# A change to a kernel

A Trainium2 kernel in Tile for eight cores. Each change is traced through the code before it is run; then its result is given, and at the end why.

## The inputs

From the reference program:

~~~python
kernel_name = 'mk_cond_seq_d1_seqx_r2_dfc1d5'
~~~

The reference program's inputs, by name, type and shape, before any split over the cores:

~~~text
x: bfloat16 [64, 128, 1024]
cond_2048: bfloat16 [64, 1024]
L0_cond_W_ada: bfloat16 [2048, 1024]
L0_cond_b_ada: bfloat16 [2048]
L0_cond_Wq: bfloat16 [1024, 1024]
L0_cond_Wkd: bfloat16 [256, 1024]
L0_cond_Wku: bfloat16 [256, 256]
L0_cond_Wvu: bfloat16 [256, 256]
L0_cond_Wo: bfloat16 [1024, 1024]
~~~

## The kernel

This version passes the check below.

~~~python
import numpy as np
import ml_dtypes
import concourse.bass as bass
from concourse import mybir
from concourse.libnrt import PhysicalAddress, get_dma_mask_from_physical, logical_to_physical_core_id
BF = mybir.dt.bfloat16
F32 = mybir.dt.float32
ACT = mybir.ActivationFunctionType
ALU = mybir.AluOpType
AX = mybir.AxisListType.X
GROUPS = [list(range(8))]
NB = 8
U = 2
EPS = 1e-05
def input_shard_spec():
    c8 = ("core_a", "core_b", "hbm")
    return {
        "x": (c8, None, None),
        "L0_cond_W_ada": (c8, None),
        "L0_cond_b_ada": (c8,),
        "L0_cond_Wq": (None, c8),
        "L0_cond_Wkd": (None, c8),
        "L0_cond_Wo": (c8, None),
    }
def _tables():
    bf = ml_dtypes.bfloat16
    freqs = 1.0 / np.float32(10000.0) ** (np.arange(0, 64, 2, dtype=np.float32) / np.float32(64))
    ang = np.arange(128, dtype=np.float32)[None, :] * freqs[:, None]
    cos = np.tile(np.cos(ang), (4, 1)).astype(bf)
    sin = np.tile(np.sin(ang), (4, 1)).astype(bf)
    neg = np.zeros((128, 4, 128), np.float32)
    for p in range(128):
        if p % 32 < 4:
            neg[p, p % 32, :] = -1.0
    return np.concatenate(
        [np.eye(128, dtype=np.float32).astype(bf), cos, sin, neg.reshape(128, 512).astype(bf)], axis=1
    )
def route(lg, node4):
    me = logical_to_physical_core_id(lg, node4, trn_type="TRN2")
    to = logical_to_physical_core_id(lg - lg % 8, node4, trn_type="TRN2")
    pa = PhysicalAddress.from_phys(to)
    return get_dma_mask_from_physical(me, to), pa.pnc, pa.rid
def kernel(tc, ins, outs):
    nc = tc.nc
    x, cond = ins["x"], ins["cond_2048"]
    w_ada, b_ada = ins["L0_cond_W_ada"], ins["L0_cond_b_ada"]
    wq, wkd = ins["L0_cond_Wq"], ins["L0_cond_Wkd"]
    wku, wvu, wo = ins["L0_cond_Wku"], ins["L0_cond_Wvu"], ins["L0_cond_Wo"]
    out = outs[0]
    tab_d = nc.inline_tensor(_tables())
    with (
        tc.sbuf_pool(name="const", bufs=1) as cp,
        tc.sbuf_pool(name="work", bufs=2) as wp,
        tc.tile_pool(name="psQ", bufs=1, space=bass.MemoryType.PSUM) as psQ,
        tc.tile_pool(name="psO", bufs=1, space=bass.MemoryType.PSUM) as psO,
        tc.tile_pool(name="dram", bufs=1, space=bass.MemoryType.DRAM) as dp,
    ):
        sp_cm = tc.sbuf_pool(name="stage", bufs=1)
        sp = sp_cm.__enter__()
        rank0 = nc.sync.partition_id() == 0
        def bank(pool, tag):
            return lambda shape, dt=F32: pool.tile(shape, dt, name=tag, tag=tag)
        q0, q1, o0, o1 = bank(psQ, "q0"), bank(psQ, "q1"), bank(psO, "o0"), bank(psO, "o1")
        flip = dict(q=0, o=0)
        def qmm(shape, dt=F32):
            flip["q"] ^= 1
            return (q1, q0)[flip["q"]](shape, dt)
        def omm(shape, dt=F32):
            flip["o"] ^= 1
            return (o1, o0)[flip["o"]](shape, dt)
        psP_cm = tc.tile_pool(name="psP", bufs=4, space=bass.MemoryType.PSUM)
        psP = psP_cm.__enter__()
        def pmm(shape, dt=F32):
            return psP.tile(shape, dt, name="pp", tag="pp")
        def smm(shape, dt=F32):
            return psS.tile(shape, dt, name="S", tag="S")
        tab = cp.tile([128, 896], BF, name="tab")
        ident_t = cp.tile([128, 128], BF, name="ident")
        ident = ident_t[:]
        negsel = tab[:, 256:768].rearrange("p (j s) -> p j s", j=4)
        ones = cp.tile([128, 64], BF, name="ones")
        epst = cp.tile([128, 1], F32, name="epst")
        cond_s = sp.tile([128, 512], BF, name="cond_s")
        ada_s = sp.tile([128, 2, 1024], BF, name="ada_s")
        b_s = sp.tile([1, 256], BF, name="b_s")
        wq_s = sp.tile([128, 8, 128], BF, name="wq_s")
        wq_mine = [sp.tile([128, n], BF, name=f"wq_mine{i}") for i, n in enumerate((256, 256, 512))]
        wkd_s = sp.tile([128, 2, 128], BF, name="wkd_s")
        wkd_mine = sp.tile([128, 256], BF, name="wkd_mine")
        wku_s = sp.tile([128, 2, 256], BF, name="wku_s")
        wvu_s = sp.tile([128, 2, 256], BF, name="wvu_s")
        wo_s = sp.tile([128, 1024], BF, name="wo_s")
        xs = [cp.tile([128, 1024], BF, name=f"x{b}") for b in range(NB)]
        zw = cp.tile([128, 128], BF, name="zw")
        nc.vector.memset(zw[:], 0.0)
        nc.scalar.dma_start(out=ident, in_=tab_d[:, 0:128])
        nc.sync.dma_start(out=cond_s[:], in_=cond[:, :].rearrange("b (h k) -> (b h) k", h=2))
        nc.sync.dma_start(out=ada_s[:, 0], in_=w_ada[0:128, :])
        nc.scalar.dma_start(out=ada_s[:, 1], in_=w_ada[128:256, :])
        nc.scalar.preload_act_table_set("natural_log_exp_and_others")
        nc.sync.dma_start(out=b_s[:], in_=b_ada[:].rearrange("(o k) -> o k", o=1))
        nc.sync.dma_start(out=xs[0][:], in_=x[0, :, :])
        nc.sync.dma_start(out=wq_s[:], in_=wq[:, :].rearrange("(p r) k -> p r k", r=8))
        nc.sync.dma_start(out=wkd_s[:], in_=wkd[:, :].rearrange("(p r) k -> p r k", r=2))
        nc.sync.dma_start(out=xs[1][:], in_=x[1, :, :])
        nc.sync.dma_start(out=wku_s[:], in_=wku[:, :].rearrange("(r p) k -> p r k", p=128))
        nc.sync.dma_start(out=wvu_s[:], in_=wvu[:, :].rearrange("(r p) k -> p r k", p=128))
        nc.gpsimd.memset(ones[:], 1.0)
        nc.gpsimd.memset(epst[:], EPS)
        mtz = []
        for i in range(2):
            z = cp.tile([128, 128], BF, name=f"mtz{i}")
            nc.gpsimd.memset(z[:], 0.0)
            mtz.append(z)
        man = tc.manual_schedule(engines={mybir.EngineType.PE, mybir.EngineType.DVE, mybir.EngineType.Activation})
        man.__enter__()
        def tp8(dst, src):
            for kc in range(8):
                nc.tensor.transpose(dst[:, kc * 128 : kc * 128 + 128], src[:, kc * 128 : kc * 128 + 128], ident)
        condT = sp.tile([128, 8, 64], BF, name="condT")
        adaT = [sp.tile([128, 8, 128], BF, name=f"adaT{r}") for r in range(2)]
        warm_ps = pmm([128, 512])
        def warm(n):
            for i in range(n):
                nc.tensor.matmul(warm_ps[:, 0:128], lhsT=zw[:], rhs=zw[:], start=True, stop=True)
        warm(24)
        t = pmm([128, 1024], BF)
        for kk in range(4):
            nc.tensor.transpose(t[:, kk * 128 : kk * 128 + 128], cond_s[:, kk * 128 : kk * 128 + 128], ident)
        nc.vector.tensor_copy(
            condT[:].rearrange("p (h k) b -> p k b h", h=2), t[:, 0:512].rearrange("p (k b h) -> p k b h", k=4, h=2)
        )
        pr = pmm([128, 512])
        for r in range(2):
            for hh in range(2):
                t = (pmm if r == 0 else omm)([128, 1024], BF)
                for kk in range(4):
                    kc = hh * 4 + kk
                    nc.tensor.transpose(t[:, kk * 128 : kk * 128 + 128], ada_s[:, r, kc * 128 : kc * 128 + 128], ident)
                dst = adaT[r][:, hh * 4 : hh * 4 + 4, :]
                tv = t[:, 0:512].rearrange("p (k o) -> p k o", k=4)
                if hh == 0:
                    nc.scalar.copy(dst, tv)
                elif r == 0:
                    nc.vector.tensor_copy(dst, tv)
                else:
                    for i in (0, 2):
                        nc.vector.tensor_copy(dst[:, i : i + 2], tv[:, i : i + 2])
        for r in range(2):
            o = pr[:, r * 64 : r * 64 + 64]
            nc.tensor.matmul(o, lhsT=b_s[:, r * 128 : r * 128 + 128], rhs=ones[0:1, 0:64], start=True, stop=False)
            for kc in range(8):
                nc.tensor.matmul(o, lhsT=adaT[r][:, kc, :], rhs=condT[:, kc, :], start=False, stop=(kc == 7))
        proj = cp.tile([128, 8, 2, 8], F32, name="proj")
        mod = cp.tile([128, 8, 2, 8], F32, name="mod")
        nc.scalar.copy(proj[:].rearrange("p s r b -> p r s b"), pr[:, 0:128].rearrange("p (r s b) -> p r s b", r=2, s=8))
        wkt = pmm([128, 512])
        for r in range(2):
            nc.tensor.matmul(
                wkt[:, 0:256].rearrange("p (o r) -> p o r", r=2)[:, :, r], lhsT=wkd_s[:, r, :], rhs=ident, start=True, stop=True
            )
        wqt = [pmm([128, 512]), qmm([128, 512])]
        idv = ident.rearrange("p (g jf a) -> p g jf a", g=4, jf=8)
        for r in range(8):
            for h in range(2):
                ov = wqt[h][:].rearrange("p (jf g a r) -> p g jf a r", jf=4, g=4, a=4)
                nc.tensor.matmul(ov[:, :, :, :, r], lhsT=wq_s[:, r, :], rhs=idv[:, :, 4 * h : 4 * h + 4, :], start=True, stop=True)
        xhs, hTs, Q, B, lnt = {}, {}, {}, {}, {}
        def bn_half(b, s, end=True):
            if s == 0:
                st = wp.tile([128, 2, 6], F32, name="st", bufs=3)
                mv = wp.tile([128, 2], F32, name="mv", bufs=3)
                rs = wp.tile([128, 1], F32, name="rs", bufs=3)
                lnt[b] = mv, rs, st
            mv, rs, st = lnt[b]
            nc.vector.bn_stats(st[:, s, :], xs[b][:, s * 512 : s * 512 + 512])
            return bn_end(b) if s == 1 and end else None
        def bn_end(b):
            mv, rs, st = lnt[b]
            return nc.vector.bn_aggr(mv[:], st[:])
        def bn(b):
            bn_half(b, 0)
            return bn_half(b, 1)
        def rstd(b):
            mv, rs, _ = lnt[b]
            nc.scalar.activation(rs[:], mv[:, 1:2], ACT.Ln, bias=epst[:])
            nc.scalar.activation(rs[:], rs[:], ACT.Exp, scale=-0.5)
        def xhat(b):
            mv, rs, _ = lnt.pop(b)
            xh = xhs[b] = wp.tile([128, 1024], BF, name="xh", bufs=3)
            nc.vector.tensor_scalar(xh[:], xs[b][:], mv[:, 0:1], rs[:], op0=ALU.subtract, op1=ALU.mult)
        nc.scalar.copy(wkd_mine[:], wkt[:, 0:256])
        bn(0)
        nc.scalar.copy(wq_mine[0][:], wqt[0][:, 0:256])
        rstd(0)
        nc.scalar.copy(wq_mine[1][:], wqt[0][:, 256:512])
        gate = nc.scalar.copy(wq_mine[2][:], wqt[1][:])
        modw = mod[:].rearrange("p s r b -> p s (r b)")
        wqT = [cp.tile([128, 8, n, 128], BF, name=f"wqT{i}") for i, n in enumerate((2, 2, 4))]
        wkdT = cp.tile([128, 8, 256], BF, name="wkdT")
        gat = [(wkdT[:], wkd_mine)] + [(w[:].rearrange("p r c m -> p r (c m)"), m) for w, m in zip(wqT, wq_mine)]
        with tc.collective(replica_groups=GROUPS, shared_outs=[modw] + [d for d, _ in gat], sems=5) as cc:
            inc = cc.remote_dma_broadcast_einops(
                modw, proj[:].rearrange("p s r b -> p s (r b)"), remote_sem=cc.sems[0], rearrange="R P S F -> S P R F"
            )
            incs = [
                cc.remote_dma_broadcast_einops(d, m[:], remote_sem=cc.sems[1 + h], repeat="R p f -> S p R f")
                for h, (d, m) in enumerate(gat)
            ]
            cc.wait_inc(cc.sems[0], inc, acquire=[modw])
            for h, (d, _) in enumerate(gat):
                cc.wait_inc(cc.sems[1 + h], incs[h], acquire=[d])
        def late_load(out, in_, after):
            ld = nc.sync.dma_start(out=out, in_=in_)
            tc.add_manual_dep(
                ld.ins, after.ins.name,
                mybir.DependencyInfo(mybir.DependencyClass.Sync, mybir.DependencyReason.DATA), reason="exchange first",
            )
        warm(8)
        late_load(tab[:, 0:256], tab_d[:, 128:384], gate)
        late_load(xs[2][:], x[2, :, :], gate)
        late_load(wo_s[:], wo[:, :], gate)
        late_load(tab[:, 256:768], tab_d[:, 384:896], gate)
        for b in range(3, NB):
            late_load(xs[b][:], x[b, :, :], gate)
        wkuT = cp.tile([128, 2, 2, 4, 32], BF, name="wkuT")
        wvuT = cp.tile([128, 2, 256], BF, name="wvuT")
        woT = cp.tile([128, 8, 8, 128], BF, name="woT")
        modf = mod[:].rearrange("p R r b -> p (R r) b")
        modA = cp.tile([128, 8, 8], F32, name="modA")
        modB = modf[:, 8:16, :]
        def wkv_prep():
            t = pmm([128, 1024], BF)[:]
            for r in range(2):
                for c in range(2):
                    lo = (c * 2 + r) * 128
                    nc.tensor.transpose(t[:, lo : lo + 128], wku_s[:, r, c * 128 : c * 128 + 128], ident)
                    nc.tensor.transpose(t[:, 512 + lo : 640 + lo], wvu_s[:, r, c * 128 : c * 128 + 128], ident)
            def evac():
                for c in range(2):
                    nc.scalar.copy(
                        wkuT[:, c].rearrange("p f g i -> p g f i"),
                        t[:, c * 256 : c * 256 + 256].rearrange("p (g f i) -> p g f i", g=4, f=2),
                    )
                nc.scalar.copy(wvuT[:], t[:, 512:1024].rearrange("p (c o) -> p c o", c=2))
            return evac
        wo_mine = sp.tile([128, 8, 128], BF, name="wo_mine")
        wop = sp.tile([128, 8, 4, 32], BF, name="wop")
        def wo_perm():
            wv = wo_s[:].rearrange("p (g j f i) -> p f j g i", g=4, j=4, f=2)
            for f in range(2):
                nc.gpsimd.tensor_copy(wop[:, f * 4 : f * 4 + 4], wv[:, f])
        def wo_gather():
            t = omm([128, 1024], BF)
            tp8(t, wop[:].rearrange("p c g i -> p (c g i)"))
            nc.scalar.copy(wo_mine[:], t[:].rearrange("p (c n) -> p c n", c=8))
            dst = woT[:].rearrange("p r c n -> p r (c n)")
            with tc.collective(replica_groups=GROUPS, shared_outs=[dst], sems=1) as cc:
                inc = cc.remote_dma_broadcast_einops(
                    dst, wo_mine[:].rearrange("p c n -> p (c n)"), remote_sem=cc.sems[0], repeat="R p f -> S p R f"
                )
                cc.wait_inc(cc.sems[0], inc, acquire=[dst])
        def tr_pe1(b, mk):
            hTs[b] = wp.tile([128, 8, 128], BF, name="hT")
            t = mk([128, 1024], BF)
            tp8(t, xhs[b][:])
            return t
        def tr_mod1(b, t):
            for kc in range(8):
                nc.scalar.activation(
                    hTs[b][:, kc, :], t[:, kc * 128 : kc * 128 + 128], ACT.Identity,
                    scale=modA[:, kc, b : b + 1], bias=modB[:, kc, b : b + 1],
                )
        def tr(b, mk=qmm):
            tr_mod1(b, tr_pe1(b, mk))
        def tr_pe(b, mk, cut=4):
            hTs[b] = wp.tile([128, 8, 128], BF, name="hT")
            ts = [mk([128, 1024], BF), mk([128, 1024], BF)]
            for kc in range(8):
                i, k = (0, kc) if kc < cut else (1, kc - cut)
                nc.tensor.transpose(ts[i][:, k * 128 : k * 128 + 128], xhs[b][:, kc * 128 : kc * 128 + 128], ident)
            return ts
        def tr_mod(b, ts, cut=4):
            for kc in range(8):
                i, k = (0, kc) if kc < cut else (1, kc - cut)
                src, dst = ts[i][:, k * 128 : k * 128 + 128], hTs[b][:, kc, :]
                if i == 0:
                    nc.vector.tensor_scalar(dst, src, modA[:, kc, b : b + 1], modB[:, kc, b : b + 1], op0=ALU.mult, op1=ALU.add)
                else:
                    nc.scalar.activation(dst, src, ACT.Identity, scale=modA[:, kc, b : b + 1], bias=modB[:, kc, b : b + 1])
        def q_mm(b, h, jj, mk=qmm):
            alloc(b)
            if jj == 0:
                qps[b, h] = mk([128, 512])
            w = wqT[jj] if h == 0 else wqT[2][:, :, 2 * jj : 2 * jj + 2]
            for f in range(2):
                c0 = (f * 2 + jj) * 128
                for kc in range(8):
                    nc.tensor.matmul(
                        qps[b, h][:, c0 : c0 + 128], lhsT=w[:, kc, f, :], rhs=hTs[b][:, kc, :], start=(kc == 0), stop=(kc == 7)
                    )
            if jj == 1:
                nc.scalar.copy(Q[b]["q"][:, :, 2 * h : 2 * h + 2, :], qps.pop((b, h))[:].rearrange("p (f j t) -> p f j t", f=2, j=2))
        qps = {}
        def q_j(b, h, mk=qmm):
            q_mm(b, h, 0, mk), q_mm(b, h, 1)
        def kd(b, mk):
            alloc(b)
            ps = mk([128, 512])
            for r in range(2):
                for kc in range(8):
                    nc.tensor.matmul(
                        ps[:, r * 128 : r * 128 + 128], lhsT=wkdT[:, kc, r * 128 : r * 128 + 128],
                        rhs=hTs[b][:, kc, :], start=(kc == 0), stop=(kc == 7),
                    )
            nc.scalar.copy(Q[b]["ckv"][:], ps[:, 0:256].rearrange("p (r t) -> p r t", r=2))
        def alloc(b):
            if b in Q:
                return
            Q[b] = dict(
                q=wp.tile([128, 2, 5, 128], BF, name="q_s", bufs=3),
                ckv=wp.tile([128, 2, 128], BF, name="ckv"),
                v=wp.tile([128, 256], BF, name="v_s", bufs=3),
                c=wp.tile([128, 2, 5, 128], BF, name="cq", bufs=3),
                s=wp.tile([128, 2, 5, 128], BF, name="sq", bufs=3),
                r=wp.tile([128, 2, 5, 128], BF, name="qr", bufs=3),
            )
        def kv(b, mk=qmm):
            ckv = Q[b]["ckv"]
            ps = mk([128, 512])
            for f in range(2):
                for c in range(2):
                    nc.tensor.matmul(
                        ps[:, f * 128 : f * 128 + 128], lhsT=wkuT[:, c, f].rearrange("p g i -> p (g i)"),
                        rhs=ckv[:, c, :], start=(c == 0), stop=(c == 1),
                    )
            for c in range(2):
                nc.tensor.matmul(ps[:, 256:512], lhsT=ckv[:, c, :], rhs=wvuT[:, c, :], start=(c == 0), stop=(c == 1))
            nc.scalar.copy(Q[b]["q"][:, :, 4, :], ps[:, 0:256].rearrange("p (f t) -> p f t", f=2))
            nc.scalar.copy(Q[b]["v"][:], ps[:, 256:512])
        def rope(b, lo, hi):
            q, c, s_, r = (Q[b][k][:, :, lo:hi] for k in "qcsr")
            cosb = tab[:, 0:128].unsqueeze(1).unsqueeze(1).to_broadcast([128, 2, hi - lo, 128])
            sinb = tab[:, 128:256].unsqueeze(1).unsqueeze(1).to_broadcast([128, 2, hi - lo, 128])
            nc.vector.tensor_tensor(c, q, cosb, op=ALU.mult)
            nc.vector.tensor_tensor(s_, q, sinb, op=ALU.mult)
            nc.vector.tensor_tensor(r[:, 0], c[:, 0], s_[:, 1], op=ALU.subtract)
            nc.vector.tensor_tensor(r[:, 1], c[:, 1], s_[:, 0], op=ALU.add)
        def sc(b):
            qr = Q[b]["r"]
            S = smm([128, 4, 4, 128])
            for j in range(4):
                for f in range(2):
                    for g in range(4):
                        p = slice(32 * g, 32 * g + 32)
                        nc.tensor.matmul(
                            S[:, g, j, :], lhsT=qr[p, f, j, :], rhs=qr[p, f, 4, :],
                            start=(f == 0), stop=(f == 1), tile_position=(32 * g, 0),
                        )
            mz = mtz[b % 2]
            nc.vector.reduce_max(mz[:].rearrange("p (g j) -> p g j", g=4)[:, :, 0:4], S[:], axis=AX)
        def mtr(b, mk):
            t = mk([128, 1024], BF)
            nc.tensor.transpose(t[:, 0:128], mtz[b % 2][:], ident)
            mT = B[b, "m"] = wp.tile([128, 128], BF, name="mT")
            nc.vector.tensor_copy(mT[:], t[:, 0:128])
        def stx(b):
            qr, mT = Q[b]["r"], B[b, "m"]
            ST = smm([128, 4, 4, 128])
            for f in range(2):
                for g in range(4):
                    p = slice(32 * g, 32 * g + 32)
                    nc.tensor.matmul(
                        ST[:, g].rearrange("p j t -> p (j t)"), lhsT=qr[p, f, 4, :],
                        rhs=qr[p, f, 0:4, :].rearrange("p j t -> p (j t)"),
                        start=(f == 0), stop=(f == 1), tile_position=(32 * g, 0),
                    )
            for j in range(4):
                for g in range(4):
                    p = slice(32 * g, 32 * g + 32)
                    nc.tensor.matmul(
                        ST[:, g, j, :], lhsT=negsel[p, j, :], rhs=mT[p, :],
                        start=False, stop=(j == 3), tile_position=(32 * g, 0), skip_group_check=True,
                    )
            P = B[b, "P"] = wp.tile([128, 4, 512], BF, name="P")
            STf = ST[:].rearrange("p g j t -> p g (j t)")
            for cs in (slice(0, 256), slice(256, 512)) if b == NB - 1 else (slice(0, 512),):
                nc.scalar.activation(P[:, :, cs], STf[:, :, cs], ACT.Exp, scale=0.125)
        def pv(b):
            v_s, P = Q[b]["v"], B[b, "P"]
            sums = smm([128, 4, 512])[:, 0] if b == NB - 2 else o0([128, 512])[:]
            for g in range(4):
                nc.tensor.matmul(
                    sums[32 * g : 32 * g + 32], lhsT=ones[:, 0:32], rhs=P[:, g, :],
                    start=True, stop=True, tile_position=(0, 32 * g),
                )
            Ys = [mk([128, 512])[:] for mk in (q0, q1)]
            for dh in range(2):
                for g in range(4):
                    nc.tensor.matmul(
                        Ys[dh][32 * g : 32 * g + 32, :], lhsT=v_s[:, g * 64 + dh * 32 : g * 64 + dh * 32 + 32],
                        rhs=P[:, g, :], start=True, stop=True, tile_position=(0, 32 * g),
                    )
            lns = wp.tile([128, 512], F32, name="lns")
            nc.scalar.activation(lns[:], sums, ACT.Ln)
            nc.scalar.activation(lns[:], lns[:], ACT.Exp, scale=-1.0)
            yT = B[b, "y"] = wp.tile([128, 2, 4, 128], BF, name="yT", bufs=3)
            for dh in range(2):
                nc.vector.tensor_tensor(yT[:, dh].rearrange("p j t -> p (j t)"), Ys[dh], lns[:], op=ALU.mult)
        def pv_half(b, h):
            v_s, P = Q[b]["v"], B[b, "P"]
            if h == 0:
                B[b, "y"] = wp.tile([128, 2, 4, 128], BF, name="yT", bufs=3)
                B[b, "l"] = wp.tile([128, 512], F32, name="lns")
                sm, Y = q0([128, 512])[:, 0:256], q1([128, 512])
                y0, y1 = Y[:, 0:256], Y[:, 256:512]
            else:
                sm, Y = o1([128, 512])[:, 0:256], smm([128, 4, 512])
                y0, y1 = Y[:, 0, 0:256], Y[:, 1, 0:256]
            cs = slice(256 * h, 256 * h + 256)
            for dst, lh in ((sm, lambda g: ones[:, 0:32]), (y0, lambda g: v_s[:, g * 64 : g * 64 + 32]), (y1, lambda g: v_s[:, g * 64 + 32 : g * 64 + 64])):
                for g in range(4):
                    nc.tensor.matmul(
                        dst[32 * g : 32 * g + 32, :], lhsT=lh(g), rhs=P[:, g, cs], start=True, stop=True, tile_position=(0, 32 * g)
                    )
            B[b, "h", h] = sm, y0, y1
        def norm_half(b, h):
            sm, y0, y1 = B[b, "h", h]
            cs = slice(256 * h, 256 * h + 256)
            lns = B[b, "l"][:, cs]
            nc.scalar.activation(lns, sm, ACT.Ln)
            nc.scalar.activation(lns, lns, ACT.Exp, scale=-1.0)
            for dh, y in enumerate((y0, y1)):
                nc.vector.tensor_tensor(B[b, "y"][:, dh, 2 * h : 2 * h + 2].rearrange("p j t -> p (j t)"), y, lns, op=ALU.mult)
        ots = {}
        ops = {}
        def o_mm(b, n, mk):
            yT = B[b, "y"]
            ops[b, n] = mk([128, 512])
            for k in range(8):
                dh, j = k % 2, k // 2
                nc.tensor.matmul(
                    ops[b, n][:], lhsT=yT[:, dh, j, :], rhs=woT[:, 4 * n : 4 * n + 4, dh * 4 + j, :],
                    start=(k == 0), stop=(k == 7),
                )
        def o_fin(b, n):
            if n == 0:
                ots[b] = wp.tile([128, 1024], BF, name="ot", bufs=NB)
            cs = slice(n * 512, n * 512 + 512)
            nc.vector.tensor_tensor(ots[b][:, cs], ops.pop((b, n))[:], xs[b][:, cs], op=ALU.add)
            if b in SPLIT:
                send(b, n * 512, n * 512 + 512)
            elif n == 1:
                send(b, 0, 1024)
        def o(b, n, mk):
            o_mm(b, n, mk)
            o_fin(b, n)
        def o_quarter(b, q, mk, act=False):
            if b not in ots:
                ots[b] = wp.tile([128, 1024], BF, name="ot", bufs=NB)
            yT, ps = B[b, "y"], mk([128, 512])[:, 0:256]
            def mm(lo, hi):
                for k in range(lo, hi):
                    dh, j = k // 2 % 2, k // 4 * 2 + k % 2
                    nc.tensor.matmul(
                        ps, lhsT=yT[:, dh, j, :], rhs=woT[:, 2 * q : 2 * q + 2, dh * 4 + j, :],
                        start=(k == 0), stop=(k == 7 and not act),
                    )
                if act and hi == 8:
                    nc.tensor.matmul(ps, lhsT=ident, rhs=xs[b][:, q * 256 : q * 256 + 256], start=False, stop=True)
            def fin():
                cs = slice(q * 256, q * 256 + 256)
                if act:
                    nc.scalar.copy(ots[b][:, cs], ps)
                else:
                    nc.vector.tensor_tensor(ots[b][:, cs], ps, xs[b][:, cs], op=ALU.add)
                send_own(b, cs.start, cs.stop)
                send_rest(b, cs.start)
            return mm, fin
        SPLIT = (NB - 4, NB - 3, NB - 2, NB - 1)
        HBM = 4
        recvs = {}
        def recv_make(rp):
            for b in range(NB):
                t = (
                    dp.tile([7, 128, 1024], BF, name=f"recv{b}")[:] if b < HBM
                    else rp.tile([128, 7, 1024], BF, name=f"recv{b}")[:].rearrange("p r d -> r p d")
                )
                quarters = (0, 256, 512, 768, 1024)
                cuts = {NB - 1: quarters, NB - 2: quarters, NB - 3: (0, 512, 768, 1024)}.get(b, (0, 512, 1024) if b in SPLIT else (0, 1024))
                for lo, hi in zip(cuts, cuts[1:]):
                    recvs[b, lo] = (len(recvs), t[:, :, lo:hi])
        outv = out[:, :, :].rearrange("(r b) t d -> b r t d", b=NB)
        def send_own(b, lo, hi):
            nc.sync.dma_start(out=out[b, :, lo:hi], in_=ots[b][:, lo:hi], cond=rank0, cond_hint=True)
        def send_rest(b, lo):
            k, recv = recvs[b, lo]
            src = ots[b][:, lo : lo + recv.shape[2]]
            full = recv if b < HBM else recv.rearrange("r p d -> p r d")
            for arm in tc.SwitchCoreId([mybir.EngineType.Pool], n=256):
                rank = arm.logical % 8
                if rank == 0:
                    gc.wait_entry_barrier(synchronizes=[full])
                    tot = sum(bin(route(arm.logical + r, arm.node_id_4)[0]).count("1") for r in range(1, 8))
                    gc.wait_inc(gc.sems[k], tot, acquire=[full])
                else:
                    mask, pid, rid = route(arm.logical, arm.node_id_4)
                    done = gc.sems[len(recvs) + (bin(mask).count("1") == 16)] if b in SPLIT else None
                    gc.remote_dma(
                        recv[rank - 1], src, remote_sem=gc.sems[k], local_sem=done, pid=pid, routing_id=rid, dma_engine_mask=mask
                    )
                    if done is not None:
                        last = k == len(recvs) - 1
                        gc.wait_inc(done, bin(mask).count("1"), acquire_for_writing=[src], block_collective=last)
        def send_out(b, lo, hi):
            _, recv = recvs[b, lo]
            if b < HBM:
                nc.sync.dma_start(out=outv[b, 1:8, :, lo:hi], in_=recv, cond=rank0, cond_hint=True)
            else:
                nc.sync.dma_start(
                    out=outv[b, 1:8, :, lo:hi].rearrange("r t d -> t r d"), in_=recv.rearrange("r p d -> p r d"), cond=rank0, cond_hint=True
                )
        def send(b, lo, hi):
            send_own(b, lo, hi), send_rest(b, lo), send_out(b, lo, hi)
        def mods(b, ts, cut):
            for kc in (0, 4, 1, 5, 2, 6, 3, 7):
                i, k = (0, kc) if kc < 4 else (1, kc - 4)
                src, dst = ts[i][:, k * 128 : k * 128 + 128], hTs[b][:, kc, :]
                if i == 0:
                    nc.vector.tensor_scalar(dst, src, modA[:, kc, b : b + 1], modB[:, kc, b : b + 1], op0=ALU.mult, op1=ALU.add)
                else:
                    nc.scalar.activation(dst, src, ACT.Identity, scale=modA[:, kc, b : b + 1], bias=modB[:, kc, b : b + 1])
        def kd_mm(b, mk):
            alloc(b)
            ps = [mk([128, 512]) for _ in range(2)]
            for n, kc in enumerate((0, 4, 1, 5, 2, 6, 3, 7)):
                for r in range(2):
                    nc.tensor.matmul(
                        ps[r][:, 0:128], lhsT=wkdT[:, kc, r * 128 : r * 128 + 128], rhs=hTs[b][:, kc, :], start=(n == 0), stop=(n == 7)
                    )
            return ps
        turn = [1, 0]
        def kd_copy(b, ps):
            for r in range(2):
                nc.scalar.copy(Q[b]["ckv"][:, r, :], ps[r][:, 0:128])
        bn(1)
        xhat(0)
        wkv_evac = wkv_prep()
        t0 = tr_pe(0, omm)
        rstd(1)
        nc.vector.tensor_scalar_add(modA[:], modf[:, 0:8, :], 1.0)
        xhat(1)
        t1 = tr_pe(1, pmm)
        warm(4)
        mods(0, t0, 4)
        k0 = kd_mm(0, lambda sh: (pmm, qmm)[turn.pop()](sh))
        mods(1, t1, 4)
        kd_copy(0, k0)
        k1 = kd_mm(1, omm)
        q_mm(0, 0, 0)
        kd_copy(1, k1)
        wkv_evac()
        q_mm(0, 0, 1)
        psP_cm.__exit__(None, None, None)
        psS_cm = tc.tile_pool(name="psS", bufs=1, space=bass.MemoryType.PSUM)
        psS = psS_cm.__enter__()
        wo_perm()
        rope(0, 0, 2)
        kv(0, omm)
        rope(0, 4, 5)
        q_mm(1, 0, 0)
        bn(2)
        q_j(0, 1)
        rope(0, 2, 4)
        rstd(2), xhat(2)
        q_mm(1, 0, 1)
        kv(1)
        wo_gather()
        sp_cm.__exit__(None, None, None)
        rp_cm = tc.sbuf_pool(name="recv", bufs=1)
        recv_make(rp_cm.__enter__())
        gcm = tc.collective(
            replica_groups=GROUPS,
            shared_outs=[r if r.space == bass.MemoryType.DRAM else r.rearrange("r p d -> p r d") for _, r in recvs.values()],
            sems=len(recvs) + 2, alternate_barrier_sems=True,
        )
        gc = gcm.__enter__()
        for b in range(NB):
            last = b == NB - 1
            sc(b)
            if b == 0:
                tr(2, omm)
                q_j(1, 1)
                bn_half(3, 0)
                mtr(b, q1)
                bn_half(3, 1)
                stx(b)
                rope(1, 0, 5)
                rstd(3), xhat(3)
                q_j(2, 0, q1)
                pv(b)
                continue
            if b < NB - 2:
                tr(b + 2, o1)
            if not last:
                kd(b + 1, o0)
                if b > 1:
                    q_j(b + 1, 0, q0)
                rope(b + 1, 0, 2)
            if b < NB - 2:
                if b > 1:
                    q_j(b + 1, 1, q1), kv(b + 1, o1)
                else:
                    q_j(b + 1, 1, q0), kv(b + 1, o1)
                mtr(b, o0)
                stx(b)
                rope(b + 1, 2, 5)
                if b + 3 < NB:
                    bn(b + 3)
                    rstd(b + 3)
                o(b - 1, 0, o0)
                if b + 3 < NB:
                    xhat(b + 3)
                o(b - 1, 1, o1)
                pv(b)
            elif not last:
                o_mm(b - 1, 0, o1)
                mtr(b, o0)
                o_fin(b - 1, 0)
                stx(b)
                q_j(b + 1, 1, q1), kv(b + 1, o0)
                rope(b + 1, 2, 5)
                pv(b)
                for q in (2, 3):
                    a = o_quarter(b - 1, q, (o1, o0)[q - 2], act=(q == 2))
                    a[0](0, 8), a[1]()
                send_out(b - 1, 512, 768)
            else:
                for q in range(2):
                    a = o_quarter(b - 1, q, (o1, o0)[q], act=True)
                    a[0](0, 8), a[1]()
                    send_out(*((b - 2, 768, 1024) if q == 0 else (b - 1, 0, 256)))
                a, c = o_quarter(b - 1, 2, o1), o_quarter(b - 1, 3, o0, act=True)
                a[0](0, 1)
                mtr(b, q1)
                stx(b)
                a[0](1, 8), c[0](0, 2)
                pv_half(b, 0)
                a[1]()
                send_out(b - 1, 256, 512)
                norm_half(b, 0)
                c[0](2, 4)
                pv_half(b, 1)
                c[0](4, 8)
                norm_half(b, 1)
                send_out(b - 1, 512, 768)
                c[1]()
        qs = [o_quarter(NB - 1, q, mk) for q, mk in enumerate((o1, q0, q1, o0))]
        qs[0][0](0, 4), qs[1][0](0, 3)
        qs[0][0](4, 8), qs[0][1]()
        send_out(NB - 2, 768, 1024)
        qs[1][0](3, 8), qs[1][1]()
        qs[2][0](0, 8), qs[2][1]()
        send_out(NB - 1, 0, 256)
        qs[3][0](0, 8), qs[3][1]()
        for q in range(1, 4):
            send_out(NB - 1, q * 256, q * 256 + 256)
        gcm.__exit__(None, None, None)
        rp_cm.__exit__(None, None, None)
        psS_cm.__exit__(None, None, None)
        man.__exit__(None, None, None)
~~~

## The check

Each version is built for the chip and then run in the instruction-level simulator with its race detector on. The run must end, and the outputs must be finite and agree with the reference within bounds. A version can fail by a data race, a semaphore race, a deadlock, NaN or inf, wrong values, a read of memory that it has not written, or a refusal by the build. The simulator fills memory that was never written with NaN and refuses most reads of bytes that still belong to an earlier tile. Tile gives a tile its slot at its first write; tiles of one tag take their slots in the order in which the code first writes them, while other ready work may be reordered; a deadlock over slots is found when the kernel is built.

## Change 1, to the kernel above

~~~diff
--- before.py
+++ after.py
@@ -574,7 +574,7 @@
         rope(0, 2, 4)
         rstd(2), xhat(2)
         q_mm(1, 0, 1)
-        kv(1)
+        kv(1, omm)
         wo_gather()
         sp_cm.__exit__(None, None, None)
         rp_cm = tc.sbuf_pool(name="recv", bufs=1)
@@ -596,14 +596,16 @@
                 bn_half(3, 1)
                 stx(b)
                 rope(1, 0, 5)
+                q_j(2, 0, o1)
                 rstd(3), xhat(3)
-                q_j(2, 0, q1)
                 pv(b)
                 continue
-            if b < NB - 2:
+            if 1 < b < NB - 2:
                 tr(b + 2, o1)
             if not last:
                 kd(b + 1, o0)
+                if b == 1:
+                    tr(3, o1)
                 if b > 1:
                     q_j(b + 1, 0, q0)
                 rope(b + 1, 0, 2)
@@ -611,7 +613,7 @@
                 if b > 1:
                     q_j(b + 1, 1, q1), kv(b + 1, o1)
                 else:
-                    q_j(b + 1, 1, q0), kv(b + 1, o1)
+                    q_j(b + 1, 1, q0), kv(b + 1, q1)
                 mtr(b, o0)
                 stx(b)
                 rope(b + 1, 2, 5)
~~~

### Trace

1. The diff, hunk by hunk.
 - `kv(1)` becomes `kv(1, omm)`: the PSUM tile moves from a q tag to an o tag, and the `flip` parity of both pairs changes for later callers.
 - At b=0, `q_j(2, 0, q1)` becomes `q_j(2, 0, o1)` and moves ahead of `rstd(3), xhat(3)`.
 - At b=1, `tr(3, o1)` moves from before `kd(2, o0)` to after it. The guard `1 < b < NB - 2` keeps the early call for b=2..5.
 - At b=1, `kv(2, o1)` becomes `kv(2, q1)`.
 - No semaphore, shape, SBUF tile or DRAM index is altered.

2. Parity of `omm`, where `(o1, o0)[flip]` gives o0 on odd calls. The earlier calls are two in the adaT loop (r=1), two in `tr_pe(0, omm)` and two in `kd_mm(1, omm)`, six in all, so `kv(0, omm)` gets o0. `kv(1, omm)` gets o1, `wo_gather` gets o0 (formerly o1), and `tr(2, omm)` gets o1 (formerly o0).

3. Parity of `qmm`. wqt takes q0, the second bank of `k0` q1, `q_mm(0,0,0)` q0, `q_mm(1,0,0)` q1 and `q_j(0,1)` q0. With `kv(1)` gone from this pair, `q_j(1, 1)` at b=0 gets q1 (formerly q0). No later caller uses `qmm`, because every later mk is explicit.

4. Can a one-slot tag deadlock? PE, DVE and ACT run in written order, so a cycle needs a new tile written before the old tile's last access in the code. Tag o1: kd_mm(1)'s second bank is last read by `kd_copy(1, k1)`, before `kv(1, omm)`. That tile is last read by the two `nc.scalar.copy` lines in kv. Then come `tr(2)` (read by eight activations), `q_j(2,0,o1)` (read by the copy at jj=1), `tr(3,o1)` at b=1, and `o(0,1,o1)`. Each is read out before the next starts, so o1 closes.

5. Tag o0: `kv(0)` copies out, `wo_gather` copies to `wo_mine`, and `pv(0)` sums are read by Ln. `kd(2)` is copied to ckv, `mtr(1)` is copied by DVE, `o(0,0)` is read by `o_fin`, then `pv(1)`. All are sequential.

6. Tags q0 and q1. The split group `q_mm(1,0,0)` holds q1 until `q_mm(1,0,1)`; between them only `q_j(0,1)` allocates, on q0. After that, q1 goes to `q_j(1,1)`, `mtr(0,q1)`, `pv(0)` Ys[1], `kv(2,q1)` and `pv(1)`. q0 goes to `q_j(0,1)`, `pv(0)` Ys[0], `q_j(2,1,q0)` and `pv(1)`. Ys are read by the DVE multiplies that end pv(0), ahead of `kv(2,q1)`. No nesting exists.

7. Is `q_j(2,0)` too early? It reads `hTs[2]`, filled by `tr(2, omm)` at the top of b=0, plus wqT[0] and wqT[1], awaited in the exchange. `alloc(2)` takes the third slot of q_s (bufs=3). The ACT copy now precedes `rstd(3)`. It needs only PE work after stx(0), whose inputs (mT and rope(0)) precede `xhat(3)` on DVE. No loop forms.

8. Does delaying `tr(3)` break the two hT slots? hT3 replaces hT1, last read by `q_j(1,1)` at b=0. hT2 stays live for `kd(2)` and `q_j(2,1)`. hT4 is written at b=2, after both. `xhs[3]` is written by `xhat(3)` at b=0 and read at b=1; xh4 takes xh1's slot of three. `kd(3)` and `q_j(3,0)` at b=2 find hT3 filled.

9. `kv(2,q1)` reads ckv of b=2, written by the copy in `kd(2,o0)`; ckv2 reuses ckv0, last read by `kv(0)`. `rope(2,0,2)` needs only q columns 0:2, written by `q_j(2,0)`; `rope(2,2,5)` follows both `q_j(2,1)` and `kv(2)`. At b=0 `rope(1,0,5)` follows `kv(1)` and both `q_j` halves.

10. Bank rules: each tag is one 2 KiB bank, whether [128,512] fp32 or [128,1024] bf16, so sizes do not change. The Trainium skill says a `first_mm` clears bits over the whole bank and quadrants. In kv and q_mm each accumulation group ends before the next starts in that bank, so no partial sum is lost. The row-tiled matmuls with `tile_position=(32 * g, 0)` write only S tiles, which are untouched. ACT or DVE reads and PE rewrites of one bank are ordered by the tile dependencies.

11. Loop ends: b=2..5 keep `tr(b+2, o1)` first; b=6 and 7 are unchanged. Sends, `recvs` indices and collective counts are untouched.

12. Forecast: nothing fails. The riskiest new access is `q_j(2, 0, o1)` rewriting the bank of `tr(2)`, closed by the activations of `tr_mod1(2, …)`, issued earlier. A pass is expected.

Verdict before the run: it passes the check (chance of passing: 94 in 100).

### Result

The version passed the check.

## Why change 1 passed

A near version read memory that it had not written, or went out of bounds:

~~~text
concourse.bass_interp.WorkerFailure: Worker process crashed during simulation: 1 (exit code 1), 2 (exit code 1), 3 (exit code 1), 4 (exit code 1), 5 (exit code 1), 6 (exit code 1), 7 (exit code 1), 8 (exit code 1)
Worker 1 raised RuntimeError: Attempt to read data for sbuf tensor qr_1358 (id: 109) accessed memory that's potentially conflicting with
- qr_378 (line 326, id: 63)
(The other workers' errors are in this exception's `raised`, and on stderr.)
~~~

From that version to this one:

~~~diff
--- before.py
+++ after.py
@@ -605,6 +605,6 @@
             if not last:
                 kd(b + 1, o0)
-            if b == 1:
-                tr(3, o1)
+                if b == 1:
+                    tr(3, o1)
                 if b > 1:
                     q_j(b + 1, 0, q0)
~~~

The easiest place to break was the nesting around the moved `tr(3, o1)`. Here `if b == 1:` stands inside `if not last:` and holds only that call, so `q_j(b + 1, 0, q0)` and `rope(b + 1, 0, 2)` keep their old level: the first runs at b=2..6, the second at b=1..6.

In the near version `if b == 1:` stood one level out, so the lines below at the deeper indent became its body: `if b > 1` could never hold there and `rope(b + 1, 0, 2)` ran at b=1 only. At b=2 `q_j(3, 0)` and `rope(3, 0, 2)` vanished, while `rope(3, 2, 5)` still wrote columns 2 to 4 of `r`. `sc(3)` then reads `qr[p, f, j, :]` for j=0 and 1, unwritten for b=3. The tag `qr` has `bufs=3`, so b=3 takes the slot of b=0. The message fits: `qr_1358` met bytes of `qr_378`. That these are the tiles of b=3 and b=0 is likely, as the message gives no batch.

The deciding rule comes from the check and the message: the simulator refuses most reads of bytes that still belong to an earlier tile. The new orders on o1 and q1 hold because each tile is read out, in written order, before the next tile of its tag is written.

The trace in hindsight. Steps 4 to 6 decided it: every one-slot tag is read out before its next write, and the recounted parities agree (six `omm` calls before `kv(0, omm)`; `q_j(1, 1)` is the sixth `qmm` call, so q1). Step 8 holds: hT3 replaces hT1, and `q_j(3,0)` runs at b=2.

One step has false words. Step 10: "each tag is one 2 KiB bank"; `S` is 4·4·128·4 = 8192 bytes, four banks. It is true of the q and o tags the change moves.

The gap: step 9 follows the rope column ranges only for b=1 and 2, and no step asks what `if b == 1:` encloses on the trip b=2, where the near version lost the lines that write the first columns of batch 3. The pass settles the doubts about a deadlock over slots, since that is found when the kernel is built.

To carry over. When a call is moved under a new `if` inside an unrolled loop, list which following lines the new indentation encloses, then trace a trip where the guard is false and check who writes each part of a tile that a later step reads.
